# A change to a kernel

A Trainium2 kernel in Tile for eight cores. Each change is traced through the code before it is run; then its result is given, and at the end why.

## The inputs

From the reference program:

~~~python
kernel_name = 'mk_adaln_d1_jaxref_r8_807a4a'
~~~

The reference program's inputs, by name, type and shape, before any split over the cores:

~~~text
L0_attn_x: bfloat16 [16, 256, 128]
L0_attn_W_Q: bfloat16 [128, 128]
L0_attn_W_K: bfloat16 [128, 128]
L0_attn_W_V: bfloat16 [128, 128]
L0_attn_W_O: bfloat16 [128, 128]
L0_ffn_ln_w: bfloat16 [128]
L0_ffn_Wg: bfloat16 [128, 8]
L0_ffn_bg: bfloat16 [8]
L0_ffn_W1a: bfloat16 [8, 128, 512]
L0_ffn_b1a: bfloat16 [8, 512]
L0_ffn_W1b: bfloat16 [8, 128, 512]
L0_ffn_b1b: bfloat16 [8, 512]
L0_ffn_W2: bfloat16 [8, 512, 128]
L0_ffn_b2: bfloat16 [8, 128]
L0_c: bfloat16 [16, 128]
L0_wmod: bfloat16 [128, 768]
~~~

## The kernel

This version passes the check below.

~~~python
from contextlib import ExitStack
import numpy as np
import ml_dtypes
import concourse.bass as bass
import concourse.tile as tile
from concourse import mybir
F32, BF, F16 = mybir.dt.float32, mybir.dt.bfloat16, mybir.dt.float16
A = mybir.AluOpType
AX = mybir.AxisListType
AF = mybir.ActivationFunctionType
def input_shard_spec():
    eight = ("core_a", "core_b", "hbm")
    return {"L0_attn_x": (eight, None, None), "L0_c": (eight, None)}
def _tables():
    theta = 1.0 / 10000.0 ** (np.arange(0, 8, 2, dtype=np.float32) / 8)
    ang = np.outer(np.arange(256, dtype=np.float32), theta)
    ang = np.concatenate([ang, ang], -1)
    cos, sin = np.cos(ang).T, np.sin(ang).T
    tq = np.concatenate([cos, sin, cos, sin], 0)
    tk = np.concatenate([cos, cos, sin, sin], 0)
    return np.stack([np.tile(tq, (4, 1)), np.tile(tk, (4, 1))], 1).astype(np.float16)
def _selections():
    ident = np.eye(128, dtype=np.float32)
    flip = np.zeros((8, 8), np.float32)
    for i in range(4):
        flip[i + 4, i] = -1.0
        flip[i, i + 4] = 1.0
    plain = np.eye(8, dtype=np.float32)
    sel = np.zeros((2, 128, 512), np.float32)
    for h in range(16):
        g, j = divmod(h, 4)
        c0 = g * 128 + j * 32
        for side, parts in enumerate(((plain, flip, plain, flip), (plain, plain, flip, flip))):
            for k, part in enumerate(parts):
                sel[side, 8 * h : 8 * h + 8, c0 + 8 * k : c0 + 8 * k + 8] = part
    return np.concatenate([ident, sel[0], sel[1]], 1).astype(ml_dtypes.bfloat16)
def _masks():
    big = -1e30
    k = np.arange(32)[:, None, None]
    j = np.arange(4)[None, :, None]
    n = np.arange(128)[None, None, :]
    a1 = np.where(32 * j + k > n, big, 0.0)
    rep = np.tile(np.eye(32)[:, None, :], (1, 4, 1))
    oh = np.zeros((32, 4, 128))
    for g in range(4):
        oh[g, g, :] = -1.0
    one = np.concatenate([m.reshape(32, -1) for m in (a1[:, 0:1], rep, oh, a1[:, 1:])], 1)
    a2 = np.where(n > 32 * j + k, big, 0.0).reshape(32, -1)
    tiled = np.tile(one, (4, 1))
    return np.concatenate([tiled[:, 0:768], np.tile(a2, (4, 1)), tiled[:, 768:]], 1).astype(ml_dtypes.bfloat16)
def kernel(tc: tile.TileContext, ins: dict, outs: list) -> None:
    nc = tc.nc
    x_in, out = ins["L0_attn_x"], outs[0]
    V, S, G, T = nc.vector, nc.scalar, nc.gpsimd, nc.tensor
    SCALE = float(1.0 / np.sqrt(8.0))
    SPLIT = 4
    tab_d = nc.inline_tensor(_tables(), name="rope_tables")
    sel_d = nc.inline_tensor(_selections(), name="selections")
    msk_d = nc.inline_tensor(_masks(), name="masks")
    with tc.sbuf_pool(name="const", bufs=1) as C, tc.sbuf_pool(name="work", bufs=2) as W, tc.psum_pool(
        name="ps", bufs=2
    ) as PS, ExitStack() as order:
        EN = mybir.EngineType
        order.enter_context(tc.manual_schedule(engines={EN.PE}))
        def ring(name="r"):
            return PS.tile([128, 2, 512], F32, tag="r", bufs=3, name=name)
        def small(dt=F32, name="m"):
            return PS.tile([128, 512 if dt == F32 else 1024], dt, tag="m", bufs=2, name=name)
        x = C.tile([128, 2, 2, 128], BF, name="x")
        nc.sync.dma_start(out=x[:], in_=x_in.rearrange("b (p i) d -> p b i d", i=2))
        cT = C.tile([128, 2], BF, name="cT")
        S.dma_start(out=cT[:], in_=ins["L0_c"].rearrange("b d -> d b"))
        sel = C.tile([128, 1152], BF, name="sel")
        wqkvo = C.tile([128, 4, 128], BF, name="wqkvo")
        wmod = C.tile([128, 768], BF, name="wmod")
        S.dma_start(out=wqkvo[:, 0, :], in_=ins["L0_attn_W_Q"][:, :])
        nc.sync.dma_start(out=sel[:], in_=sel_d[:, :])
        S.dma_start(out=wmod[:, 0:256], in_=ins["L0_wmod"][:, 0:256])
        S.dma_start(out=wqkvo[:, 1, :], in_=ins["L0_attn_W_K"][:, :])
        tab = C.tile([128, 2, 256], F16, name="tab")
        nc.sync.dma_start(out=tab[:], in_=tab_d[:, :, :])
        msk = C.tile([128, 1664], BF, name="msk")
        nc.sync.dma_start(out=msk[:, 0:1408], in_=msk_d[:, 0:1408])
        nc.sync.dma_start(out=wmod[:, 256:768], in_=ins["L0_wmod"][:, 256:768])
        nc.sync.dma_start(out=wqkvo[:, 2, :], in_=ins["L0_attn_W_V"][:, :])
        nc.sync.dma_start(out=wqkvo[:, 3, :], in_=ins["L0_attn_W_O"][:, :])
        rep = msk[:, 128:256].rearrange("p (g n) -> p g n", g=4)
        oh = msk[:, 256:768].rearrange("p (g n) -> p g n", g=4)
        a2 = msk[:, 768:1280].rearrange("p (j n) -> p j n", j=4)
        a1 = [msk[:, 0:128]] + [msk[:, 1280 + 128 * k : 1408 + 128 * k] for k in range(3)]
        lnw = C.tile([128, 1], BF, name="lnw")
        nc.sync.dma_start(out=lnw[:], in_=ins["L0_ffn_ln_w"].rearrange("(d one) -> d one", one=1))
        wg = C.tile([128, 8], BF, name="wg")
        nc.sync.dma_start(out=wg[:], in_=ins["L0_ffn_Wg"][:, :])
        bg = C.tile([128, 8], BF, name="bg")
        nc.sync.dma_start(out=bg[:], in_=ins["L0_ffn_bg"][:].partition_broadcast(128))
        w1a = [C.tile([128, 512], BF, name=f"w1a{e}") for e in range(8)]
        w1b = [C.tile([128, 512], BF, name=f"w1b{e}") for e in range(8)]
        w2 = [C.tile([128, 4, 128], BF, name=f"w2{e}") for e in range(8)]
        b1a = C.tile([128, 8, 4], BF, name="b1a")
        b1b = C.tile([128, 8, 4], BF, name="b1b")
        b2 = C.tile([8, 128], BF, name="b2")
        nc.sync.dma_start(out=b1a[:], in_=ins["L0_ffn_b1a"].rearrange("e (p c) -> p e c", c=4))
        nc.sync.dma_start(out=b1b[:], in_=ins["L0_ffn_b1b"].rearrange("e (p c) -> p e c", c=4))
        nc.sync.dma_start(out=b2[:], in_=ins["L0_ffn_b2"][:, :])
        for e in range(8):
            nc.sync.dma_start(out=w1a[e][:], in_=ins["L0_ffn_W1a"][e])
            nc.sync.dma_start(out=w1b[e][:], in_=ins["L0_ffn_W1b"][e])
            nc.sync.dma_start(out=w2[e][:], in_=ins["L0_ffn_W2"][e].rearrange("(p c) d -> p c d", c=4))
        nc.sync.dma_start(out=msk[:, 1408:1664], in_=msk_d[:, 1408:1664])
        S.preload_act_table_set("exp_and_others")
        wz = C.tile([128, 512], BF, name="wz")
        V.memset(wz[:], 0.0)
        pwz = small(name="pwz")
        def warm(p, n):
            for _ in range(n):
                T.matmul(p[:, 0:512], wz[:, 0:128], wz[:], start=True, stop=True, skip_group_check=True)
        warm(pwz, 10)
        ident = sel[:, 0:128]
        id16 = C.tile([128, 128], F16, name="id16")
        zero = C.tile([128, 1], F32, name="zero")
        one16 = C.tile([128, 1], F16, name="one16")
        V.memset(one16[:], 1.0)
        va = [C.tile([128, 2, 16, 9], F16, name=f"va{b}") for b in range(2)]
        mz = [C.tile([128, 256], BF, name=f"mz{b}") for b in range(2)]
        for b in range(2):
            G.memset(mz[b][:], 0.0)
            G.memset(va[b][:], 1.0)
        st = C.tile([128, 2, 2, 6], F32, name="st")
        mv = C.tile([128, 2, 2, 2], F32, name="mv")
        z = [C.tile([128, 2, 128], F16, name=f"z{b}") for b in range(2)]
        mhalf = C.tile([128, 2], F32, name="mhalf")
        V.memset(mhalf[:], -0.5)
        def rsqrt(dst, src, eps):
            V.tensor_scalar_add(dst, src, float(eps))
            G.tensor_tensor(dst, dst, mhalf[:], A.pow)
        def ln1(b):
            rs = W.tile([128, 2], F32, name="rs")
            for i in range(2):
                V.bn_stats(st[:, b, i, :], x[:, b, i, :])
            for i in range(2):
                V.bn_aggr(mv[:, b, i, :], st[:, b, i, :])
            rsqrt(rs[:], mv[:, b, :, 1], 1e-5)
            for i in range(2):
                V.tensor_scalar(z[b][:, i, :], x[:, b, i, :], mv[:, b, i, 0:1], rs[:, i : i + 1], A.subtract, A.mult)
        ln1(0)
        V.tensor_copy(id16[:], ident)
        cs = C.tile([128, 2], F32, name="cs")
        S.activation(cs[:], cT[:], AF.Exp, scale=-1.0)
        V.tensor_scalar_add(cs[:], cs[:], 1.0)
        V.reciprocal(cs[:], cs[:])
        sc = C.tile([128, 2], F16, name="sc")
        V.tensor_mul(sc[:], cs[:], cT[:])
        scb = C.tile([128, 2, 128], F16, name="scb")
        G.tensor_copy(scb[:], sc[:].unsqueeze(2).to_broadcast([128, 2, 128]))
        pm = small(name="pm")
        for k in range(2):
            T.matmul(pm[:, 2 * k : 2 * k + 2], wmod[:, k * 128 : (k + 1) * 128], sc[:], start=k == 0, stop=k == 1, skip_group_check=True)
        mT = C.tile([128, 4], F32, name="modT")
        V.tensor_copy(mT[:, 0:2], pm[:, 0:2])
        V.tensor_scalar_add(mT[:, 2:4], pm[:, 2:4], 1.0)
        ln1(1)
        wqk = C.tile([128, 2, 512], BF, name="wqk")
        p = ring("pw")
        for i in range(2):
            T.matmul(p[:, i, :], wqkvo[:, i, :], sel[:, 128 + 512 * i : 640 + 512 * i], start=True, stop=True)
        for i in range(2):
            S.copy(wqk[:, i, :], p[:, i, :])
        h1 = [C.tile([128, 256], F16, name=f"h1{b}") for b in range(2)]
        qt = [C.tile([128, 4, 256], F16, name=f"qt{b}") for b in range(2)]
        kt = [C.tile([128, 4, 256], F16, name=f"kt{b}") for b in range(2)]
        def h1_of(b):
            pz = small(F16, "pz")
            for i in range(2):
                T.transpose(pz[:, i * 128 : (i + 1) * 128], z[b][:, i, :], id16[:])
            dst = h1[b][:].rearrange("d (p i) -> d i p", i=2)
            src = pz[:, 0:256].rearrange("d (i p) -> d i p", i=2)
            if b == 0:
                V.tensor_scalar(dst, src, mT[:, 2 + b : 3 + b], mT[:, b : b + 1], A.mult, A.add)
            else:
                S.activation(dst, src, AF.Identity, bias=mT[:, b : b + 1], scale=mT[:, 2 + b : 3 + b])
        def proj(b, side):
            p = ring("pqk")
            for g in range(4):
                T.matmul(p[:, g // 2, (g % 2) * 256 : (g % 2) * 256 + 256], wqk[:, side, g * 128 : (g + 1) * 128], h1[b][:], start=g % 2 == 0, stop=g % 2 == 1, skip_group_check=True)
            return p[:].rearrange("p k (g s) -> p (k g) s", g=2)
        def tabb(side, lo, hi):
            return tab[:, side : side + 1, lo:hi].to_broadcast([128, 4, hi - lo])
        def rope(dst, src, side, lo, hi):
            V.tensor_tensor(dst[:, :, lo:hi], src[:, :, lo:hi], tabb(side, lo, hi), A.mult)
        def p1_mm(b, slots, js):
            vs = {j: slots[j // 2 % len(slots)][:].rearrange("p j (g i t) -> p j g i t", g=4, i=2)[:, j % 2] for j in js}
            for g in range(4):
                for i in range(2):
                    for j in js:
                        r = slice(32 * j, 32 * j + 32)
                        T.matmul(vs[j][:, g, i, :], qt[b][r, g, i * 128 : (i + 1) * 128], kt[b][r, g, 0:64], start=g == 0 and i == 0, stop=False, skip_group_check=True)
            for c in range(2):
                for j in js:
                    r = slice(32 * j, 32 * j + 32)
                    T.matmul(vs[j][:, :, 0, 32 * c : 32 * c + 32], a1[c][r, :], rep[r, :, :], start=False, stop=c == 1, skip_group_check=True)
        def p1_max(b, h, slot, i):
            dst = mz[b][:].rearrange("p (j k) -> p j k", j=4)[:, 2 * h : 2 * h + 2, 0:8]
            src = slot[:].rearrange("p j (m t) -> p j m t", t=64)
            if i is not None:
                dst = dst.rearrange("p j (g i) -> p j g i", i=2)[:, :, :, i]
                src = slot[:].rearrange("p j (g i t) -> p j g i t", g=4, i=2)[:, :, :, i, :]
            V.tensor_reduce(dst, src, AX.X, A.max)
        def p1_half(b, h):
            slot = ring("p1")
            p1_mm(b, [slot], (2 * h, 2 * h + 1))
            p1_max(b, h, slot, None)
        mrow = [C.tile([128, 2, 128], BF, name=f"mrow{b}") for b in range(2)]
        def m_rows(b, i, bias):
            pt = small(BF, "pt")
            T.transpose(pt[:, 0:128], mz[b][:].rearrange("p (c i) -> p i c", i=2)[:, i, :], ident)
            V.tensor_scalar_add(mrow[b][:, i, :], pt[:, 0:128], bias)
        def p1_true(b):
            mview = mz[b][:].rearrange("p (j g i) -> p j g i", j=4, i=2)
            for i in range(2):
                for tb in range(i + 1):
                    for h in range(2):
                        p = ring("p1")
                        for g in range(4):
                            for jj in range(2):
                                r = slice(64 * h + 32 * jj, 64 * h + 32 * jj + 32)
                                T.matmul(p[:, jj, g * 128 : (g + 1) * 128], qt[b][r, g, i * 128 : (i + 1) * 128], kt[b][r, g, tb * 128 : (tb + 1) * 128], start=g == 0, stop=g == 3 and tb != i, skip_group_check=True)
                        if tb == i:
                            for jt in range(4):
                                for jj in range(2):
                                    r = slice(64 * h + 32 * jj, 64 * h + 32 * jj + 32)
                                    T.matmul(p[:, jj, :].rearrange("p (g n) -> p g n", g=4)[:, :, 32 * jt : 32 * jt + 32], a1[jt][r, :], rep[r, :, :], start=False, stop=jt == 3, skip_group_check=True)
                        dst = mview[:, 2 * h : 2 * h + 2, 0:4, i]
                        ms = W.tile([128, 2, 4], F32, name="ms")
                        V.tensor_reduce(ms[:], p[:].rearrange("p j (g t) -> p j g t", g=4), AX.X, A.max)
                        if tb == 0:
                            V.tensor_copy(dst, ms[:])
                        else:
                            V.tensor_tensor(dst, dst, ms[:], A.max)
        avs, o16 = {}, {}
        den = C.tile([128, 2, 2], F32, name="den")
        def fill(b, i, tb):
            slots = [ring("p2"), ring("p2")]
            for g in range(4):
                for j in range(4):
                    r = slice(32 * j, 32 * j + 32)
                    T.matmul(slots[j // 2][:, j % 2, g * 128 : (g + 1) * 128], kt[b][r, g, tb * 128 : (tb + 1) * 128], qt[b][r, g, i * 128 : (i + 1) * 128], start=g == 0, stop=False, skip_group_check=True)
            for g in range(4):
                for j in range(4):
                    r = slice(32 * j, 32 * j + 32)
                    T.matmul(slots[j // 2][:, j % 2, g * 128 : (g + 1) * 128], oh[r, g, :], mrow[b][r, i, :], start=False, stop=g == 3 and i != tb, skip_group_check=True)
            if i == tb:
                for c in range(4):
                    for j in range(4):
                        r = slice(32 * j, 32 * j + 32)
                        T.matmul(slots[j // 2][:, j % 2, :].rearrange("p (g n) -> p g n", g=4)[:, :, 32 * c : 32 * c + 32], a2[r, c, :], rep[r, :, :], start=False, stop=c == 3, skip_group_check=True)
            ps = []
            for h in range(2):
                pe = W.tile([128, 8, 128], BF, name="pe", bufs=6)
                S.activation(pe[:], slots[h][:].rearrange("p j (g s) -> p (j g) s", g=4), AF.Exp, scale=SCALE)
                ps.append(pe)
            return ps
        def values(b, i, tb, ps):
            if tb == 0:
                avs[i] = small(name="av")
            av = avs[i]
            T.matmul(av[:, 144:512], wz[:, 0:128], wz[:, 0:368], start=tb == 0, stop=False, skip_group_check=True)
            for h in range(2):
                for jj in range(2):
                    for g in range(4):
                        hd = 4 * g + 2 * h + jj
                        T.matmul(av[:, 9 * hd : 9 * hd + 9], ps[h][:, 4 * jj + g, :], va[b][:, tb, hd, :], start=False, stop=tb == i and h + jj + g == 5, skip_group_check=True)
            if tb == i:
                avv = av[:, 0:144].rearrange("p (h k) -> p h k", k=9)
                rd = W.tile([128, 16], F32, name="rd")
                V.reciprocal(rd[:], avv[:, :, 8])
                o = W.tile([128, 16, 8], F16, name="o")
                V.tensor_tensor(o[:], avv[:, :, 0:8], rd[:].unsqueeze(2).to_broadcast([128, 16, 8]), A.mult)
                V.tensor_reduce(den[:, b, i : i + 1], avv[:, :, 8], AX.X, A.max)
                o16[i] = o
        x1 = [C.tile([128, 2, 128], F32, name=f"x1{b}") for b in range(2)]
        xnT = C.tile([128, 2, 256], F16, name="xnT")
        wgt = [C.tile([128, 2, 8], F32, name=f"wgt{b}") for b in range(2)]
        w16 = [C.tile([128, 2, 8], F16, name=f"w16{b}") for b in range(2)]
        acc = [C.tile([128, 2, 128], F32, name=f"acc{b}") for b in range(2)]
        def out_t(b):
            po = small(F16, "po")
            for i in range(2):
                T.transpose(po[:, i * 128 : (i + 1) * 128], o16[i][:].rearrange("p h k -> p (h k)"), id16[:])
            oT = W.tile([128, 256], F16, name="oT")
            (S.copy if b else V.tensor_copy)(oT[:], po[:, 0:256])
            return oT
        def out_proj(b, oT):
            ov_ = oT[:].rearrange("d (p i) -> d i p", i=2)
            px = small(name="px")
            for i in range(2):
                T.matmul(px[:, i * 128 : (i + 1) * 128], ov_[:, i, :], wo[:, b, :], start=i == 0, stop=False, skip_group_check=True)
                T.matmul(px[:, i * 128 : (i + 1) * 128], ident, x[:, b, i, :], start=False, stop=i == 1, skip_group_check=True)
            return px
        def ln2(b, px):
            pv = px[:, 0:256].rearrange("p (i d) -> p i d", i=2)
            st2 = W.tile([128, 2, 6], F32, name="st2")
            mv2 = W.tile([128, 2, 2], F32, name="mv2")
            r2 = W.tile([128, 2], F32, name="r2")
            y = W.tile([128, 2, 128], F32, name="y")
            h = W.tile([128, 2, 128], F16, name="h")
            ss = W.tile([128, 2], F32, name="ss")
            xn = W.tile([128, 2, 128], F16, name="xn")
            for i in range(2):
                V.bn_stats(st2[:, i, :], pv[:, i, :])
            for i in range(2):
                V.bn_aggr(mv2[:, i, :], st2[:, i, :])
            rsqrt(r2[:], mv2[:, :, 1], 1e-5)
            for i in range(2):
                V.scalar_tensor_tensor(y[:, i, :], pv[:, i, :], mv2[:, i, 0:1], cb1[:, b, :], A.subtract, A.mult)
            S.copy(x1[b][:], pv)
            yield
            for i in range(2):
                V.scalar_tensor_tensor(h[:, i, :], y[:, i, :], r2[:, i : i + 1], sb[:, b, :], A.mult, A.add)
            for i in range(2):
                sq = W.tile([128, 128], F16, name="sq")
                V.scalar_tensor_tensor(sq[:], h[:, i, :], 1.0, h[:, i, :], A.mult, A.mult, accum_out=ss[:, i : i + 1])
            rsqrt(ss[:], ss[:], 128.0 * float(np.finfo(np.float32).eps))
            yield
            for i in range(2):
                V.tensor_scalar(xn[:, i, :], h[:, i, :], ss[:, i : i + 1], None, A.mult)
            yield
            pt = small(F16, "pxn")
            for i in range(2):
                T.transpose(pt[:, i * 128 : (i + 1) * 128], xn[:, i, :], id16[:])
            V.tensor_scalar(xnT[:, b, :], pt[:, 0:256], lnw2[:], None, A.mult)
            yield
        wT = [C.tile([8, 256], F16, name=f"wT{b}") for b in range(2)]
        def router(b):
            pl = small(name="pl")
            for i in range(2):
                T.matmul(pl[:, 8 * i : 8 * i + 8], xnT[:, b, i * 128 : (i + 1) * 128], wg[:], start=i == 0, stop=i == 1, skip_group_check=True)
            lg = W.tile([128, 2, 8], F32, name="lg")
            top = W.tile([128, 2, 8], F32, name="top")
            nv = W.tile([128, 2], F32, name="nv")
            ex = W.tile([128, 2, 8], F32, name="ex")
            V.tensor_tensor(lg[:], pl[:, 0:16].rearrange("p (i e) -> p i e", i=2), bg[:].unsqueeze(1).to_broadcast([128, 2, 8]), A.add)
            for i in range(2):
                V.max(top[:, i, :], lg[:, i, :])
            V.tensor_tensor(nv[:], top[:, :, 0], top[:, :, 1], A.add)
            V.scalar_tensor_tensor(ex[:], nv[:].unsqueeze(2).to_broadcast([128, 2, 8]), -0.5, lg[:], A.mult, A.add)
            S.activation(ex[:], ex[:], AF.Tanh, bias=zero[:])
            yield
            V.tensor_scalar(ex[:], ex[:], 0.5, 0.5, A.mult, A.add)
            for i in range(2):
                V.scalar_tensor_tensor(wgt[b][:, i, :], lg[:, i, :], top[:, i, 1:2], ex[:, i, :], A.is_ge, A.mult)
            V.tensor_copy(w16[b][:], wgt[b][:])
            yield
        def gates_t(b):
            pw = small(F16, "pw")
            for i in range(2):
                T.transpose(pw[0:8, i * 128 : (i + 1) * 128], w16[b][:, i, :], id16[:])
            S.copy(wT[b][:], pw[0:8, 0:256])
        def add_bias(b):
            pb = small(name="pb")
            for i in range(2):
                T.matmul(pb[:, i * 128 : (i + 1) * 128], wT[b][:, i * 128 : (i + 1) * 128], b2[:], start=i == 0, stop=i == 1, skip_group_check=True)
            bt = W.tile([128, 2, 128], F32, name="bt")
            S.copy(bt[:], pb[:, 0:256].rearrange("p (i d) -> p i d", i=2))
            G.tensor_tensor(acc[b][:], acc[b][:], bt[:], A.add)
        h1_of(0)
        pq = proj(0, 0)
        rope(qt[0], pq, 0, 0, 256)
        pk = proj(0, 1)
        rope(kt[0], pk, 1, 0, 64)
        h1_of(1)
        s0 = [ring("p1"), ring("p1")]
        p1_mm(0, s0, (0, 1, 2, 3))
        rope(kt[0], pk, 1, 64, 256)
        p1_max(0, 0, s0[0], 0)
        p1_max(0, 1, s0[1], 0)
        p1_max(0, 0, s0[0], 1)
        modb = C.tile([128, 2, 4, 128], F32, name="modb")
        def modulation(b):
            pmb = small(name="pmb")
            warm(pmb, 1)
            T.matmul(pmb[:], scb[:, b, :], wmod[:, 256:768], start=True, stop=True)
            S.copy(modb[:, b, :, :], pmb[:].rearrange("p (k d) -> p k d", k=4))
        qk1 = [C.tile([128, 4, 256], F16, name=f"qk1{k}") for k in range(2)]
        pq1 = proj(1, 0)
        S.copy(qk1[0][:], pq1)
        pvo = small(name="pvo")
        warm(pvo, 2)
        T.matmul(pvo[:, 0:128], wqkvo[:, 2, :], ident, start=True, stop=False, skip_group_check=True)
        T.matmul(pvo[:, 128:256], wqkvo[:, 3, :], ident, start=False, stop=True, skip_group_check=True)
        wv = C.tile([128, 128], BF, name="wv")
        S.copy(wv[:], pvo[:, 0:128])
        woT = C.tile([128, 128], F32, name="woT")
        S.copy(woT[:], pvo[:, 128:256])
        def vals(b):
            pv = small(name="pv")
            warm(pv, 1)
            for i in range(2):
                T.matmul(pv[:, i * 128 : (i + 1) * 128], h1[b][:, i * 128 : (i + 1) * 128], wv[:], start=i == 0, stop=i == 1, skip_group_check=True)
            S.copy(va[b][:, :, :, 0:8], pv[:, 0:256].rearrange("p (q h i) -> p q h i", q=2, h=16))
        BIAS = float(72.0 / SCALE)
        m_rows(0, 0, BIAS)
        p1_max(0, 1, s0[1], 1)
        modulation(0)
        pk1 = proj(1, 1)
        S.copy(qk1[1][:], pk1)
        P = {(0, 0): fill(0, 0, 0)}
        m_rows(0, 1, BIAS)
        V.tensor_tensor(qt[1][:], qk1[0][:], tabb(0, 0, 256), A.mult)
        V.tensor_tensor(kt[1][:], qk1[1][:], tabb(1, 0, 256), A.mult)
        vals(0)
        ga = C.tile([128, 2, 128], F32, name="ga")
        gb = C.tile([128, 2, 128], F32, name="gb")
        wo = C.tile([128, 2, 128], F16, name="wo")
        def clamp(E, dst, raw, nm):
            pos = C.tile([128, 2, 128], F32, name=nm + "pos")
            hi = C.tile([128, 2, 128], F32, name=nm + "hi")
            lo = C.tile([128, 2, 128], F32, name=nm + "lo")
            E.tensor_scalar(pos[:], raw, 0.0, 0.5, A.is_ge, A.mult)
            E.tensor_scalar(hi[:], raw, 0.25, -0.25, A.max, A.add)
            E.tensor_scalar(lo[:], raw, -0.25, 0.25, A.min, A.add)
            E.tensor_scalar(pos[:], pos[:], 1.0, -0.25, A.mult, A.add)
            E.tensor_tensor(hi[:], hi[:], lo[:], A.add)
            E.tensor_tensor(dst[:], hi[:], pos[:], A.add)
        order.enter_context(tc.manual_schedule(engines={EN.DVE, EN.Activation}))
        p1_half(1, 0)
        vals(1)
        modulation(1)
        p1_half(1, 1)
        P[0, 1] = fill(0, 1, 0)
        values(0, 0, 0, P[0, 0])
        for i in range(2):
            m_rows(1, i, BIAS)
        P[0, 2] = fill(0, 1, 1)
        values(0, 1, 0, P[0, 1])
        clamp(V, ga, modb[:, :, 0, :], "ga")
        for b in range(2):
            G.tensor_tensor(wo[:, b, :], woT[:], ga[:, b, :], A.mult)
        cb1 = C.tile([128, 2, 128], F16, name="cb1")
        sb = C.tile([128, 2, 128], F16, name="sb")
        G.tensor_scalar(cb1[:], modb[:, :, 2, :], 1.0, None, A.add)
        G.tensor_copy(sb[:], modb[:, :, 1, :])
        lnw2 = C.tile([128, 1], F32, name="lnw2")
        G.tensor_scalar(lnw2[:], lnw[:], float(np.sqrt(128.0)), None, A.mult)
        P[1, 0] = fill(1, 0, 0)
        values(0, 1, 1, P[0, 2])
        P[1, 1] = fill(1, 1, 0)
        oT0 = out_t(0)
        values(1, 0, 0, P[1, 0])
        l0 = ln2(0, out_proj(0, oT0))
        next(l0)
        P[1, 2] = fill(1, 1, 1)
        next(l0)
        values(1, 1, 0, P[1, 1])
        next(l0)
        values(1, 1, 1, P[1, 2])
        S.activation(zero[:], wz[:, 0:1], AF.Silu)
        next(l0)
        oT1 = out_t(1)
        clamp(G, gb, modb[:, :, 3, :], "gb")
        wgb = [[C.tile([128, 2, 128], F32, name=f"wgb{b}{k}") for k in range(1 + b)] for b in range(2)]
        t1 = [C.tile([128, 2, 128], F32, name=f"t1{b}") for b in range(2)]
        mine = [C.tile([128, 2, 128], BF, name=f"mine{b}") for b in range(2)]
        def ab_mm(e, c, lo, n):
            p = ring("ab")
            xs = xnT[:].rearrange("p b s -> p (b s)")[:, lo : lo + n]
            T.matmul(p[:, 0, 0:n], w1a[e][:].rearrange("p (f c) -> p c f", c=4)[:, c, :], xs, start=True, stop=True)
            T.matmul(p[:, 1, 0:n], w1b[e][:].rearrange("p (f c) -> p c f", c=4)[:, c, :], xs, start=True, stop=True)
            return p
        def ab_glu(p, e, c, n, keep=None):
            s_ = W.tile([128, 512], F16, name="s_", bufs=3)
            S.activation(s_[:, 0:n], p[:, 0, 0:n], AF.Silu, bias=b1a[:, e, c : c + 1])
            u_ = W.tile([128, 512], F16, name="u_", bufs=8) if keep is None else keep[c]
            V.scalar_tensor_tensor(u_[:, 0:n], p[:, 1, 0:n], b1b[:, e, c : c + 1], s_[:, 0:n], A.add, A.mult)
            return u_
        def gate_rows(b, e, k):
            G.tensor_tensor(wgb[b][k][:], gb[:, b : b + 1, :].to_broadcast([128, 2, 128]), wgt[b][:, :, e : e + 1].to_broadcast([128, 2, 128]), A.mult)
        def residual(b):
            G.tensor_tensor(t1[b][:], acc[b][:], gb[:, b : b + 1, :].to_broadcast([128, 2, 128]), A.mult)
            G.tensor_tensor(t1[b][:], t1[b][:], x1[b][:], A.add)
        def down(py, e, us, bs, cs_):
            nt = 2 * len(bs)
            for q in range(nt):
                for c in cs_:
                    T.matmul(py[:, q * 128 : (q + 1) * 128], us[c][:, q * 128 : (q + 1) * 128], w2[e][:, c, :], start=q + c == 0, stop=q == nt - 1 and c == 3, skip_group_check=True)
        def join(e, py, bs, on_act):
            for k, b in enumerate(bs):
                src = py[:, 256 * k : 256 * k + 256].rearrange("p (i d) -> p i d", i=2)
                first_ = e == 0 and b == 0 or e == SPLIT and b == 1
                yw = acc[b] if first_ else W.tile([128, 2, 128], F32, name="yw", bufs=4)
                kind = ends.get((e, b))
                if kind is not None:
                    V.tensor_tensor(yw[:], src, wgb[b][kind][:], A.mult)
                    if kind == 0:
                        V.tensor_tensor(mine[b][:], yw[:], t1[b][:], A.add)
                    else:
                        G.tensor_tensor(t1[b][:], t1[b][:], yw[:], A.add)
                    continue
                if b in on_act:
                    for i in range(2):
                        S.activation(yw[:, i, :], src[:, i, :], AF.Copy, scale=wgt[b][:, i, e : e + 1])
                else:
                    V.tensor_tensor(yw[:], src, wgt[b][:, :, e : e + 1].to_broadcast([128, 2, 128]), A.mult)
                if not first_:
                    G.tensor_tensor(acc[b][:], acc[b][:], yw[:], A.add)
        carry = [C.tile([128, 256], F16, name=f"carry{c}") for c in range(4)]
        def run(items, hooks={}, todo=None, hold=False, begun=()):
            begun = list(begun)
            def at(item, k):
                for f in hooks.get((item, k), ()):
                    f()
            for item, (e, lo, n, bs, on_act) in enumerate(items):
                us, last = [], item == len(items) - 1
                for c in range(4):
                    p = begun.pop(0) if begun else ab_mm(e, c, lo, n)
                    us.append(ab_glu(p, e, c, n, carry if last and hold else None))
                    at(item, c)
                    if c == 1 and todo:
                        py, rest_, e_, us_, bs_, act_ = todo
                        down(py, e_, us_, bs_, rest_)
                        join(e_, py, bs_, act_)
                        at(item, "join")
                if hold and last:
                    return e, us, bs, on_act
                py = small(name="py")
                down(py, e, us, bs, (0, 1))
                at(item, "down")
                todo = (py, (2, 3), e, us, bs, on_act)
            py, rest_, e_, us_, bs_, act_ = todo
            down(py, e_, us_, bs_, rest_)
            join(e_, py, bs_, act_)
        ends = {(7, 0): 0, (SPLIT - 2, 1): 1, (SPLIT - 1, 1): 0}
        first = [(e, 0, 256, (0,), (0,) if e % 2 else ()) for e in range(SPLIT)]
        both = [(e, 0, 512, (0, 1), (1,)) for e in range(SPLIT, 8)]
        rest = [(e, 256, 256, (1,), (1,)) for e in range(SPLIT)]
        flag = C.tile([1, 1], mybir.dt.int32, name="flag")
        def unsafe():
            bad = C.tile([128, 4], F16, name="bad")
            V.tensor_scalar(bad[:], den[:].rearrange("p b i -> p (b i)"), 1e36, None, A.is_gt)
            pf = small(name="pf")
            T.matmul(pf[0:1, 0:4], one16[:], bad[:], start=True, stop=True)
            V.tensor_reduce(flag[:], pf[0:1, 0:4], AX.X, A.max)
        begun = [ab_mm(*first[0][:1], c, *first[0][1:3]) for c in range(2)]
        l1 = ln2(1, out_proj(1, oT1))
        r0 = router(0)
        step = lambda g: (lambda: next(g))
        next(l1)
        next(r0)
        held = run(
            first,
            {
                (0, 1): [step(l1)],
                (0, 2): [step(r0)],
                (0, 3): [step(l1)],
                (0, "down"): [unsafe],
                (1, 1): [step(l1)],
                (2, 3): [lambda: gates_t(0)],
            },
            hold=True,
            begun=begun,
        )
        every = [C.tile([128, 8, 256], BF, name=f"every{b}") for b in range(2)]
        ov = out.rearrange("(r b) (p i) d -> b p r (i d)", b=2, i=2)
        nb = len(both)
        def finish(cc, held):
            def send(b):
                cc.remote_dma_broadcast_einops(every[b][:], mine[b][:].rearrange("p i d -> p (i d)"), remote_sem=cc.sems[b], repeat="R p f -> S p R f")
            run(
                both + rest,
                {
                    (0, 1): [step(r1)],
                    (0, 3): [step(r1)],
                    (1, 1): [lambda: gates_t(1)],
                    (1, 3): [lambda: add_bias(0)],
                    (2, 1): [lambda: add_bias(1), lambda: gate_rows(0, 7, 0)],
                    (nb - 1, 3): [lambda: residual(0)],
                    (nb, "join"): [lambda: send(0)],
                    (nb + 1, 0): [lambda: gate_rows(1, SPLIT - 1, 0), lambda: gate_rows(1, SPLIT - 2, 1)],
                    (nb + 2, 2): [lambda: residual(1)],
                },
                (small(name="py"), (0, 1, 2, 3), *held),
            )
            send(1)
        with tc.collective(replica_groups=[list(range(8))], shared_outs=[every[0][:], every[1][:]], sems=2) as cc:
            reg = nc.values_load(flag[0:1, 0:1], min_val=0, max_val=512)
            with tc.If(reg == 0, preferred_fallthrough_block=True) as safe:
                r1 = router(1)
                finish(cc, held)
            with safe.Else():
                for b in range(2):
                    p1_true(b)
                    for i in range(2):
                        m_rows(b, i, 0.0)
                    for i in range(2):
                        for tb in range(i + 1):
                            values(b, i, tb, fill(b, i, tb))
                    for _ in ln2(b, out_proj(b, out_t(b))):
                        pass
                for _ in router(0):
                    pass
                gates_t(0)
                r1 = router(1)
                finish(cc, run(first, hold=True))
            for b in range(2):
                cc.wait_inc(cc.sems[b], 16, acquire=[every[b][:]])
        for b in range(2):
            for k in range(2):
                (nc.sync, nc.scalar)[k * b].dma_start(out=ov[b, :, 4 * k : 4 * k + 4], in_=every[b][:, 4 * k : 4 * k + 4, :])
~~~

## The check

Each version is built for the chip and then run in the instruction-level simulator with its race detector on. The run must end, and the outputs must be finite and agree with the reference within bounds. A version can fail by a data race, a semaphore race, a deadlock, NaN or inf, wrong values, a read of memory that it has not written, or a refusal by the build. The simulator fills memory that was never written with NaN and refuses most reads of bytes that still belong to an earlier tile. Tile gives a tile its slot at its first write; tiles of one tag take their slots in the order in which the code first writes them, while other ready work may be reordered; a deadlock over slots is found when the kernel is built. The race detector takes semaphore waits and drains, with what follows from them, as order. Queue order serves between TensorE's matmuls and transposes, except in the row-tile case below; on another engine it does not order a compute instruction's write after an earlier compute instruction's read, whatever the distance. It also counts as data races, when nothing orders them, two engines on one PSUM bank and 32-partition quadrant, reads included; two matmuls from different row tiles of one tiling mode into one bank and quadrant; and two Pool instructions in which different Q7 cores both read or both write the same 16 partitions, the cores being counted from each operand's start partition. A wait on an engine's compute instruction covers its earlier compute instructions. Most reads of SBUF or PSUM bytes last written under another tensor's name are refused, padding included.

## Change 1, to the kernel above

~~~diff
--- before.py
+++ after.py
@@ -313,7 +313,6 @@
             rsqrt(r2[:], mv2[:, :, 1], 1e-5)
             for i in range(2):
                 V.scalar_tensor_tensor(y[:, i, :], pv[:, i, :], mv2[:, i, 0:1], cb1[:, b, :], A.subtract, A.mult)
-            S.copy(x1[b][:], pv)
             yield
             for i in range(2):
                 V.scalar_tensor_tensor(h[:, i, :], y[:, i, :], r2[:, i : i + 1], sb[:, b, :], A.mult, A.add)
@@ -321,6 +320,7 @@
                 sq = W.tile([128, 128], F16, name="sq")
                 V.scalar_tensor_tensor(sq[:], h[:, i, :], 1.0, h[:, i, :], A.mult, A.mult, accum_out=ss[:, i : i + 1])
             rsqrt(ss[:], ss[:], 128.0 * float(np.finfo(np.float32).eps))
+            S.copy(x1[b][:], pv)
             yield
             for i in range(2):
                 V.tensor_scalar(xn[:, i, :], h[:, i, :], ss[:, i : i + 1], None, A.mult)
@@ -328,6 +328,7 @@
             pt = small(F16, "pxn")
             for i in range(2):
                 T.transpose(pt[:, i * 128 : (i + 1) * 128], xn[:, i, :], id16[:])
+            yield
             V.tensor_scalar(xnT[:, b, :], pt[:, 0:256], lnw2[:], None, A.mult)
             yield
         wT = [C.tile([8, 256], F16, name=f"wT{b}") for b in range(2)]
@@ -335,6 +336,7 @@
             pl = small(name="pl")
             for i in range(2):
                 T.matmul(pl[:, 8 * i : 8 * i + 8], xnT[:, b, i * 128 : (i + 1) * 128], wg[:], start=i == 0, stop=i == 1, skip_group_check=True)
+            yield
             lg = W.tile([128, 2, 8], F32, name="lg")
             top = W.tile([128, 2, 8], F32, name="top")
             nv = W.tile([128, 2], F32, name="nv")
@@ -344,6 +346,7 @@
                 V.max(top[:, i, :], lg[:, i, :])
             V.tensor_tensor(nv[:], top[:, :, 0], top[:, :, 1], A.add)
             V.scalar_tensor_tensor(ex[:], nv[:].unsqueeze(2).to_broadcast([128, 2, 8]), -0.5, lg[:], A.mult, A.add)
+            yield
             S.activation(ex[:], ex[:], AF.Tanh, bias=zero[:])
             yield
             V.tensor_scalar(ex[:], ex[:], 0.5, 0.5, A.mult, A.add)
@@ -355,14 +358,18 @@
             pw = small(F16, "pw")
             for i in range(2):
                 T.transpose(pw[0:8, i * 128 : (i + 1) * 128], w16[b][:, i, :], id16[:])
+            yield
             S.copy(wT[b][:], pw[0:8, 0:256])
+            yield
         def add_bias(b):
             pb = small(name="pb")
             for i in range(2):
                 T.matmul(pb[:, i * 128 : (i + 1) * 128], wT[b][:, i * 128 : (i + 1) * 128], b2[:], start=i == 0, stop=i == 1, skip_group_check=True)
+            yield
             bt = W.tile([128, 2, 128], F32, name="bt")
             S.copy(bt[:], pb[:, 0:256].rearrange("p (i d) -> p i d", i=2))
             G.tensor_tensor(acc[b][:], acc[b][:], bt[:], A.add)
+            yield
         h1_of(0)
         pq = proj(0, 0)
         rope(qt[0], pq, 0, 0, 256)
@@ -483,109 +490,119 @@
             for q in range(nt):
                 for c in cs_:
                     T.matmul(py[:, q * 128 : (q + 1) * 128], us[c][:, q * 128 : (q + 1) * 128], w2[e][:, c, :], start=q + c == 0, stop=q == nt - 1 and c == 3, skip_group_check=True)
-        def join(e, py, bs, on_act):
-            for k, b in enumerate(bs):
-                src = py[:, 256 * k : 256 * k + 256].rearrange("p (i d) -> p i d", i=2)
-                first_ = e == 0 and b == 0 or e == SPLIT and b == 1
-                yw = acc[b] if first_ else W.tile([128, 2, 128], F32, name="yw", bufs=4)
-                kind = ends.get((e, b))
-                if kind is not None:
-                    V.tensor_tensor(yw[:], src, wgb[b][kind][:], A.mult)
-                    if kind == 0:
-                        V.tensor_tensor(mine[b][:], yw[:], t1[b][:], A.add)
-                    else:
-                        G.tensor_tensor(t1[b][:], t1[b][:], yw[:], A.add)
-                    continue
-                if b in on_act:
-                    for i in range(2):
-                        S.activation(yw[:, i, :], src[:, i, :], AF.Copy, scale=wgt[b][:, i, e : e + 1])
+        def gate(e, py, bs, k, act):
+            b = bs[k]
+            src = py[:, 256 * k : 256 * k + 256].rearrange("p (i d) -> p i d", i=2)
+            first_ = e == 0 and b == 0 or e == SPLIT and b == 1
+            yw = acc[b] if first_ else W.tile([128, 2, 128], F32, name="yw", bufs=4)
+            kind = ends.get((e, b))
+            if kind is not None:
+                V.tensor_tensor(yw[:], src, wgb[b][kind][:], A.mult)
+                if kind == 0:
+                    V.tensor_tensor(mine[b][:], yw[:], t1[b][:], A.add)
                 else:
-                    V.tensor_tensor(yw[:], src, wgt[b][:, :, e : e + 1].to_broadcast([128, 2, 128]), A.mult)
-                if not first_:
-                    G.tensor_tensor(acc[b][:], acc[b][:], yw[:], A.add)
+                    G.tensor_tensor(t1[b][:], t1[b][:], yw[:], A.add)
+                return
+            if act:
+                for i in range(2):
+                    S.activation(yw[:, i, :], src[:, i, :], AF.Copy, scale=wgt[b][:, i, e : e + 1])
+            else:
+                V.tensor_tensor(yw[:], src, wgt[b][:, :, e : e + 1].to_broadcast([128, 2, 128]), A.mult)
+            if not first_:
+                G.tensor_tensor(acc[b][:], acc[b][:], yw[:], A.add)
         carry = [C.tile([128, 256], F16, name=f"carry{c}") for c in range(4)]
-        def run(items, hooks={}, todo=None, hold=False, begun=()):
+        steps = [(e, 0, 256, (0,)) for e in range(SPLIT)] + [(e, 0, 512, (0, 1)) for e in range(SPLIT, 8)] + [(e, 256, 256, (1,)) for e in range(SPLIT)]
+        us = {}
+        def slots(lo, hi, hooks, begun=()):
             begun = list(begun)
-            def at(item, k):
-                for f in hooks.get((item, k), ()):
+            pys = {}
+            for k in range(lo, hi):
+                m, c = divmod(k, 4)
+                e, at, n, bs = steps[m]
+                p = begun.pop(0) if begun else ab_mm(e, c, at, n)
+                us[k] = ab_glu(p, e, c, n, carry if m == SPLIT - 1 else None)
+                for q in (4, 6):
+                    d = k - q
+                    if d >= 0 and d % 4 == 0:
+                        finish_step(d // 4, (q - 4, q - 3), pys)
+                for f in hooks.get(k, ()):
                     f()
-            for item, (e, lo, n, bs, on_act) in enumerate(items):
-                us, last = [], item == len(items) - 1
-                for c in range(4):
-                    p = begun.pop(0) if begun else ab_mm(e, c, lo, n)
-                    us.append(ab_glu(p, e, c, n, carry if last and hold else None))
-                    at(item, c)
-                    if c == 1 and todo:
-                        py, rest_, e_, us_, bs_, act_ = todo
-                        down(py, e_, us_, bs_, rest_)
-                        join(e_, py, bs_, act_)
-                        at(item, "join")
-                if hold and last:
-                    return e, us, bs, on_act
-                py = small(name="py")
-                down(py, e, us, bs, (0, 1))
-                at(item, "down")
-                todo = (py, (2, 3), e, us, bs, on_act)
-            py, rest_, e_, us_, bs_, act_ = todo
-            down(py, e_, us_, bs_, rest_)
-            join(e_, py, bs_, act_)
+                d = k - 7
+                if d >= 0 and d % 4 == 0:
+                    gates_of(d // 4, pys, True)
+            if hi == 4 * len(steps):
+                for q in (0, 2):
+                    finish_step(len(steps) - 1, (q, q + 1), pys)
+                gates_of(len(steps) - 1, pys, True)
+        def finish_step(m, cs_, pys):
+            e, at, n, bs = steps[m]
+            if cs_[0] == 0:
+                pys[m] = small(name="py")
+            down(pys[m], e, [us[4 * m + c] for c in range(4)] if cs_[0] else [us[4 * m + c] for c in range(2)], bs, cs_)
+            if cs_[0]:
+                gates_of(m, pys, False)
+        def on_act(m, k):
+            return len(steps[m][3]) == 2 and k == 1 or len(steps[m][3]) == 1 and m % 2 == 0
+        def gates_of(m, pys, act):
+            e, at, n, bs = steps[m]
+            for k in range(len(bs)):
+                if on_act(m, k) and (e, bs[k]) not in ends:
+                    if act:
+                        gate(e, pys[m], bs, k, True)
+                elif not act:
+                    gate(e, pys[m], bs, k, False)
         ends = {(7, 0): 0, (SPLIT - 2, 1): 1, (SPLIT - 1, 1): 0}
-        first = [(e, 0, 256, (0,), (0,) if e % 2 else ()) for e in range(SPLIT)]
-        both = [(e, 0, 512, (0, 1), (1,)) for e in range(SPLIT, 8)]
-        rest = [(e, 256, 256, (1,), (1,)) for e in range(SPLIT)]
         flag = C.tile([1, 1], mybir.dt.int32, name="flag")
         def unsafe():
             bad = C.tile([128, 4], F16, name="bad")
             V.tensor_scalar(bad[:], den[:].rearrange("p b i -> p (b i)"), 1e36, None, A.is_gt)
+            yield
             pf = small(name="pf")
             T.matmul(pf[0:1, 0:4], one16[:], bad[:], start=True, stop=True)
+            yield
             V.tensor_reduce(flag[:], pf[0:1, 0:4], AX.X, A.max)
-        begun = [ab_mm(*first[0][:1], c, *first[0][1:3]) for c in range(2)]
-        l1 = ln2(1, out_proj(1, oT1))
-        r0 = router(0)
-        step = lambda g: (lambda: next(g))
-        next(l1)
-        next(r0)
-        held = run(
-            first,
-            {
-                (0, 1): [step(l1)],
-                (0, 2): [step(r0)],
-                (0, 3): [step(l1)],
-                (0, "down"): [unsafe],
-                (1, 1): [step(l1)],
-                (2, 3): [lambda: gates_t(0)],
-            },
-            hold=True,
-            begun=begun,
+            yield
+        def ahead(n):
+            return [ab_mm(0, c, 0, 256) for c in range(n)]
+        def step(g):
+            return lambda: next(g)
+        begun = ahead(2)
+        l1, r0, r1, ok, g0 = ln2(1, out_proj(1, oT1)), router(0), router(1), unsafe(), gates_t(0)
+        L, R0, R1, U, G0 = step(l1), step(r0), step(r1), step(ok), step(g0)
+        R0()
+        slots(
+            0,
+            16,
+            {0: [L], 1: [L], 2: [R0], 3: [L, R0], 4: [R0], 5: [U], 6: [L], 7: [L], 8: [U, G0], 9: [U, G0], 10: [R1], 11: [R1], 12: [R1], 14: [R1]},
+            begun,
         )
         every = [C.tile([128, 8, 256], BF, name=f"every{b}") for b in range(2)]
         ov = out.rearrange("(r b) (p i) d -> b p r (i d)", b=2, i=2)
-        nb = len(both)
-        def finish(cc, held):
+        def finish(cc):
             def send(b):
                 cc.remote_dma_broadcast_einops(every[b][:], mine[b][:].rearrange("p i d -> p (i d)"), remote_sem=cc.sems[b], repeat="R p f -> S p R f")
-            run(
-                both + rest,
+            G1, B0, B1 = step(gates_t(1)), step(add_bias(0)), step(add_bias(1))
+            slots(
+                16,
+                48,
                 {
-                    (0, 1): [step(r1)],
-                    (0, 3): [step(r1)],
-                    (1, 1): [lambda: gates_t(1)],
-                    (1, 3): [lambda: add_bias(0)],
-                    (2, 1): [lambda: add_bias(1), lambda: gate_rows(0, 7, 0)],
-                    (nb - 1, 3): [lambda: residual(0)],
-                    (nb, "join"): [lambda: send(0)],
-                    (nb + 1, 0): [lambda: gate_rows(1, SPLIT - 1, 0), lambda: gate_rows(1, SPLIT - 2, 1)],
-                    (nb + 2, 2): [lambda: residual(1)],
+                    17: [G1],
+                    18: [G1],
+                    19: [B0, lambda: gate_rows(0, 7, 0)],
+                    20: [B0],
+                    21: [B1],
+                    22: [B1],
+                    32: [lambda: residual(0)],
+                    35: [lambda: send(0)],
+                    37: [lambda: gate_rows(1, SPLIT - 1, 0), lambda: gate_rows(1, SPLIT - 2, 1)],
+                    43: [lambda: residual(1)],
                 },
-                (small(name="py"), (0, 1, 2, 3), *held),
             )
             send(1)
         with tc.collective(replica_groups=[list(range(8))], shared_outs=[every[0][:], every[1][:]], sems=2) as cc:
             reg = nc.values_load(flag[0:1, 0:1], min_val=0, max_val=512)
             with tc.If(reg == 0, preferred_fallthrough_block=True) as safe:
-                r1 = router(1)
-                finish(cc, held)
+                finish(cc)
             with safe.Else():
                 for b in range(2):
                     p1_true(b)
@@ -594,13 +611,13 @@
                     for i in range(2):
                         for tb in range(i + 1):
                             values(b, i, tb, fill(b, i, tb))
-                    for _ in ln2(b, out_proj(b, out_t(b))):
-                        pass
-                for _ in router(0):
+                    for g in (ln2(b, out_proj(b, out_t(b))), router(b)):
+                        for _ in g:
+                            pass
+                for _ in gates_t(0):
                     pass
-                gates_t(0)
-                r1 = router(1)
-                finish(cc, run(first, hold=True))
+                slots(0, 16, {})
+                finish(cc)
             for b in range(2):
                 cc.wait_inc(cc.sems[b], 16, acquire=[every[b][:]])
         for b in range(2):
~~~

### Trace

**Step 1. Hunks in order.**
- `ln2`: `S.copy(x1[b][:], pv)` moves from segment 1 to segment 2, so `px` (tag "m") lives longer. A new `yield` stands between the `pxn` transposes and the write of `xnT[:, b, :]`.
- `router`: new yields after the `pl` matmuls and before the Tanh.
- `gates_t` and `add_bias` become generators, with a yield between PSUM write and PSUM read (`pw`, `pb`, tag "m").
- `join` becomes `gate`, and `run` becomes `slots`, `finish_step` and `gates_of`. `py` is tag "m", the `ab` tiles are tag "r", and `u_` has 8 buffers.
- `unsafe` becomes a three-segment generator around `pf` (tag "m").
- New hook tables for k = 0..15 and 16..47. The Else branch drains its generators with `for`.

**Step 2. `slots` arithmetic.** For step m, chunks 4m..4m+3 are made. `finish_step(m,(0,1))` runs at k = 4m+4, `finish_step(m,(2,3))` at 4m+6, and the ScalarE gate at 4m+7.
- First trip, m=0: k = 4, 6, 7.
- Middle trip, m=3: k = 16, 18, 19. All three fall in the second call, so its fresh `pys` holds `pys[3]`.
- m=10: k = 44, 46, 47. Step 11 is closed by the block under `if hi == 4 * len(steps)`.

No key of `pys` crosses between calls. `us[12..15]` are the `carry` tiles, which the Else branch refills through `slots(0, 16, {})`. Indices close.

**Step 3. `u_` buffers.** At k = 4m+5 the live ones are 4m+2..4m+5 plus those still being read, at most six against `bufs=8`. This closes.

**Step 4. Counts of generator steps.** `ln2` now yields five times: after `y`, after `x1`, after `xn`, after the transposes, after `xnT`.
- `L` fires at k = 0, 1, 3, 6, 7: five, complete.
- `router` yields four times. `R0` fires once before `slots`, then at 2, 3, 4. `R1` fires at 10, 11, 12, 14. Both complete.
- `U` fires at 5, 8, 9, and its three segments all run. `G0` fires at 8 and 9, also complete.

That leaves `l0`. Is it advanced five times? The unchanged text has `next(l0)` after `P[1, 0]`'s values, after `P[1, 2] = fill(1, 1, 1)`, after `values(1, 1, 0, ...)` and after the Silu: four. The hunk headers agree that nothing between was edited (offset +7 both after the `gates_t`/`add_bias` hunk and at 483→490). The fourth `next` stops at the new yield, after the transposes. `V.tensor_scalar(xnT[:, b, :], ...)` for b=0 is never issued on the main path.

**Step 5. Consequence for `xnT`.** `begun = ahead(2)` calls `ab_mm(0, c, 0, 256)`, which reads `xnT` columns 0..255, that is batch 0. `R0()` reads `xnT[:, 0, ...]` too. The only earlier writer would have been the missing segment. The first write to the tile at all is `L`'s fifth step at k=7, into batch 1.

So the first matmuls read bytes that nobody has written. Since the slot comes with the first write, this read precedes the slot as well. How the builder treats a read before the first write is not printed. If the kernel reaches the simulator, the read meets unwritten memory.

**Step 6. Live tiles of tag "m" (`bufs=2`), early trips.** Before `slots`: `px` and `pl`, two. k=1 frees `px` (x1 copy), and k=2 frees `pl` (`lg`). k=4 opens `py0`, freed by its ScalarE gate at 7. k=6 opens `pxn` beside it, and `V.tensor_scalar` reads that at 7. Never three so far.

**Step 7. k=8.** Order in the code: `ab_mm` chunk 8, its glu, then `finish_step(1,(0,1))` writes `py1`, which stays live until k=10 because `on_act(1,0)` is false and its gate runs with `finish_step(1,(2,3))`. Hooks follow as `8: [U, G0]`.
- `U` second segment: `pf = small(name="pf")` and its matmul. Its reader `V.tensor_reduce(flag[:], ...)` is the third segment, at k=9.
- `G0` first segment: `pw = small(F16, "pw")` and its transposes. Its reader is at k=9.

That makes `py1`, `pf` and `pw`: three live tiles on two slots. Can `pw` get a slot?
- From `py1`: needs `down` for chunks 2, 3 at k=10, TensorE work behind `pw`.
- From `pf`: needs the `tensor_reduce` at k=9, which the code places behind `ab_glu` of chunk 9 on VectorE. That instruction, `V.scalar_tensor_tensor(u_[:, 0:n], p[:, 1, 0:n], ...)`, needs the chunk-9 matmuls, which come after the `pw` transposes on TensorE.

`tc.manual_schedule` names PE, then DVE and Activation, so both orders are taken from the code. The cycle is: `pw` transpose → release of `pf` → `tensor_reduce` → glu 9 → chunk-9 matmuls → `pw` transpose. The old code ran `unsafe` and `gates_t` whole, each beside one `py`, so their readers came before any later TensorE work.

**Step 8. Remaining hooks.** k=10..11: `pl` beside `py1` at most. k=17..18: `pw` beside `py3`, which ends at 18 because m=3 is not on ScalarE. k=19..20: `pb` beside `py4`. k=21..22: the second `pb` beside `py4`. These all stay at two, so k=8 is the only overflow.

**Step 9. Ends and sends.** Step 7's batch-0 gate is not on ScalarE, so `mine[0]` is written at k=34, after `residual(0)` at 32, and `send(0)` comes at 35. `gate_rows(1, ...)` at 37 precede the gate of step 10 at k=46. `residual(1)` at 43 follows the step-9 gate at 42. Both sends read what has been written.

**Step 10. Weighing.** Two faults stand. The unwritten `xnT` half is certain in the dataflow, but a read of unwritten memory is met in the simulator unless the builder objects first. The slot cycle at k=8 holds under the ordering that `manual_schedule` asks for on PE and DVE, and it is met when the kernel is built. The `xnT` read that waits for a slot, while its first write waits behind that read, would stop the build likewise. The forecast is a deadlock found at build time, with a read of unwritten memory as the next most likely result.

Verdict before the run: it deadlocks (chance of passing: 2 in 100).

### Result

The version deadlocked.

~~~text
concourse.bass_interp.DeadlockException: Deadlock detected!
Tile pw_1083 (needed by I-1084, InstMatmult from kernel.py::360) is waiting for a slot of tag 'm' of pool 'ps' (bufs=2); all of that tag's slots are held by pf_1081, py_1076.
If the tiles on a line above must be live at the same time, raise bufs= for their tag or give some of them another tag.
Core 0, ins I-1085, InstMatmult from kernel.py::360 deadlocked waiting for instruction I-1084, InstMatmult from kernel.py::360 to start in instruction I-1085
Core 0, ins I-1087, InstMatmult from kernel.py::474 deadlocked waiting for instruction I-1085, InstMatmult from kernel.py::360 to start in instruction I-1087
Core 0, ins I-1088, InstMatmult from kernel.py::475 deadlocked waiting for instruction I-1087, InstMatmult from kernel.py::474 to start in instruction I-1088
Core 0, ins I-1090, InstActivation from kernel.py::479 deadlocked waiting for instruction I-1087, InstMatmult from kernel.py::474 to complete in instruction I-1090
Core 0, ins I-1090, InstActivation from kernel.py::479 deadlocked waiting for instruction I-1088, InstMatmult from kernel.py::475 to complete in instruction I-1090
Core 0, ins I-1092, InstTensorScalarPtr from kernel.py::481 deadlocked waiting for instruction I-1088, InstMatmult from kernel.py::475 to complete in instruction I-1092
Core 0, ins I-1092, InstTensorScalarPtr from kernel.py::481 deadlocked waiting for instruction I-1090, InstActivation from kernel.py::479 to complete in instruction I-1092
Core 0, ins I-1093, InstTensorReduce from kernel.py::563 deadlocked waiting for instruction I-1092, InstTensorScalarPtr from kernel.py::481 to start in instruction I-1093
Core 0, ins I-1094, InstTensorCopy from kernel.py::362 deadlocked waiting for instruction I-1085, InstMatmult from kernel.py::360 to complete in instruction I-1094
Core 0, ins I-1094, InstTensorCopy from kernel.py::362 deadlocked waitin
~~~

## Trying a fix

Step 7 found it: pw_1083 for I-1084 waits on py_1076 and pf_1081, whose reduce I-1093 waits through I-1092. The message is cut. Two more slips need mending: step 4's missing fifth `next(l0)`, and `B1` at 22 reading `acc[1]` before its first write at 23.

~~~diff
--- before.py
+++ after.py
@@ -464,4 +464,5 @@
         S.activation(zero[:], wz[:, 0:1], AF.Silu)
         next(l0)
+        next(l0)
         oT1 = out_t(1)
         clamp(G, gb, modb[:, :, 3, :], "gb")
@@ -574,5 +575,5 @@
             0,
             16,
-            {0: [L], 1: [L], 2: [R0], 3: [L, R0], 4: [R0], 5: [U], 6: [L], 7: [L], 8: [U, G0], 9: [U, G0], 10: [R1], 11: [R1], 12: [R1], 14: [R1]},
+            {0: [L], 1: [L], 2: [R0], 3: [L, R0], 4: [R0], 5: [U], 6: [L], 7: [L], 8: [U], 9: [U], 10: [R1], 11: [R1], 12: [R1, G0], 13: [G0], 14: [R1]},
             begun,
         )
@@ -591,6 +592,6 @@
                     19: [B0, lambda: gate_rows(0, 7, 0)],
                     20: [B0],
-                    21: [B1],
-                    22: [B1],
+                    24: [B1],
+                    25: [B1],
                     32: [lambda: residual(0)],
                     35: [lambda: send(0)],
~~~

At 8 and 9 only `py1` and `pf` are live; at 12 and 13 only `py2` and `pw`, since `pl` was read at 11. The fifth `next(l0)` writes batch 0 of `xnT` before `ahead(2)`. `B1` at 24 and 25 follows the first write of `acc[1]` and puts `pb` beside `py5`, again two tiles. Indices and the other hooks close on recount; the remaining risk is a fault that the deadlock hid. Chance of passing: 86 in 100.

The patched version passed the check.

The run confirms that the three edits together pass; the patched version was not run on a chip. It does not show that the `next(l0)` and `B1` edits were each needed, since no run tested one alone. The patch cures the slot cycle and keeps the generators. It gives up only the early place of `G0`, now four and four hooks later, and of `B1`, three later.

## Why change 1 failed

The deciding rule is that a slot frees only after the tile's last use, while `tc.manual_schedule` keeps PE and DVE in code order. The code gives the schedule and the message confirms the slot wait. Before the change, `unsafe` and `gates_t` each issued their PSUM reader straight after the writer, so that read stood ahead of any later TensorE work and `pf` and `pw` were never both open.

On a chip. The build stops while the instructions are being ordered, so no program exists and nothing reaches a chip.

The trace in hindsight. Step 7 decided it.

- Step 7, "each beside one `py`", is false for `gates_t`: at `(2, 3)` item 1's `py` was already joined and item 2's not yet opened, so none was live.
- Step 10, "would stop the build likewise", is false: the message shows that ordering had passed the `begun` matmuls and reached k=8.
- Step 10, "Two faults stand", is false: there are three. `B1` at 22 adds into `acc[1]` before its first write, and the ScalarE gate at k=23 then overwrites the sum, which drops the bias. Step 8 counted only slots there.

The missing fifth `next(l0)` is a real fault of the changed code, and the patch adds the call. How the check would meet it, or the `acc[1]` fault, was not shown by any run.

To carry over. When helpers are split into generators and stepped from a hook table, count at each hook the tiles of the tag whose last use is still unissued. A count above `bufs` deadlocks when every last use that would free a slot is kept behind the write that wants the slot. Count also the `next` calls at every call site, and check that each accumulation step follows the first write of its accumulator.
